# Edge-list staging moved from VectorE to ScalarE, selection reading the int16 destination table directly, and a narrower slot-table scan

A Trainium2 kernel in raw Bass, reviewed for correctness before it was run.

## The reference

~~~python
import numpy as np
import jax
import jax.numpy as jnp
def _softmax(x, axis=-1):
    return jax.nn.softmax(x, axis=axis)
def _gelu(x):
    return jax.nn.gelu(x, approximate=True)
def _silu(x):
    return jax.nn.silu(x)
def _sigmoid(x):
    return jax.nn.sigmoid(x)
def _layernorm(x, axis=-1, eps=1e-05):
    m = jnp.mean(x, axis=axis, keepdims=True)
    v = jnp.var(x, axis=axis, keepdims=True)
    return (x - m) / jnp.sqrt(v + eps)
def _scatter_add(tgt, idx, src, axis=0):
    return tgt.at[idx].add(src)
def _segment_sum(src, seg, n):
    return jax.ops.segment_sum(src, seg, n)
kernel_name = 'mk_gnn_ffn_d1_gnn_r8_e6b54f'
def setup_inputs(seed: int=0):
    np.random.seed(seed)
    _w = jnp.asarray
    def _rec_inputs():
        import jax
        import jax.numpy as jnp
        _gk = jax.random.key(seed)
        x = -0.0006008 + 1.001 * jax.random.normal(jax.random.fold_in(_gk, 1), (6250, 256), jnp.float32)
        src = jax.random.randint(jax.random.fold_in(_gk, 2), (100000,), 0, 6250, jnp.int32)
        dst = jax.random.randint(jax.random.fold_in(_gk, 3), (100000,), 0, 6250, jnp.int32)
        _o = jnp.argsort(dst, stable=True)
        src = src[_o]
        dst = dst[_o]
        return (x, src, dst)
    x, src, dst = _rec_inputs()
    def _L0_gnn_setup():
        import jax, jax.numpy as jnp
        import numpy as np
        N_NODES = 1250
        N_EDGES = 40000
        D_IN = 256
        D_OUT = 256
        key = jax.random.key(seed)
        k1, k2, k3, k4 = jax.random.split(key, 4)
        x = jax.random.normal(k1, (N_NODES, D_IN), dtype=jnp.float32)
        edge_index = jax.random.randint(k2, (2, N_EDGES), 0, N_NODES, dtype=jnp.int64)
        weight = jax.random.normal(k3, (2 * D_IN, D_OUT), dtype=jnp.float32) / np.sqrt(2 * D_IN)
        bias = jax.random.normal(k4, (D_OUT,), dtype=jnp.float32)
        return {'x': x, 'edge_index': edge_index, 'weight': weight, 'bias': bias}
    _L0_gnn_all = _L0_gnn_setup()
    _L0_gnn_in = {k: v for k, v in _L0_gnn_all.items() if k in ('weight', 'bias')}
    del _L0_gnn_all
    def _L0_ffn_setup():
        import math
        import jax, jax.numpy as jnp
        import numpy as np
        CAPACITY_FACTOR = 1.25
        key = jax.random.key(seed)
        ks = jax.random.split(key, 5)
        B, L, D, F, E = (8, 1024, 256, 1024, 8)
        h = jax.random.normal(ks[0], (B, L, D), dtype=jnp.float32)
        gate_w = jax.random.normal(ks[1], (D, E), dtype=jnp.float32) * 0.02
        gate_b = jnp.zeros((E,), dtype=jnp.float32)
        w1 = jax.random.normal(ks[2], (E, D, F), dtype=jnp.float32) * (1.0 / math.sqrt(D))
        b1 = jnp.zeros((E, F), dtype=jnp.float32)
        w2 = jax.random.normal(ks[3], (E, F, D), dtype=jnp.float32) * (1.0 / math.sqrt(F))
        b2 = jnp.zeros((E, D), dtype=jnp.float32)
        return {'h': h, 'gate_w': gate_w, 'gate_b': gate_b, 'w1': w1, 'b1': b1, 'w2': w2, 'b2': b2}
    _L0_ffn_all = _L0_ffn_setup()
    _L0_ffn_in = {k: v for k, v in _L0_ffn_all.items() if k in ('gate_w', 'gate_b', 'w1', 'b1', 'w2', 'b2')}
    del _L0_ffn_all
    return {'x': x, 'src': src, 'dst': dst, 'L0_gnn_weight': _L0_gnn_in['weight'], 'L0_gnn_bias': _L0_gnn_in['bias'], 'L0_ffn_gate_w': _L0_ffn_in['gate_w'], 'L0_ffn_gate_b': _L0_ffn_in['gate_b'], 'L0_ffn_w1': _L0_ffn_in['w1'], 'L0_ffn_b1': _L0_ffn_in['b1'], 'L0_ffn_w2': _L0_ffn_in['w2'], 'L0_ffn_b2': _L0_ffn_in['b2']}
def reference(x, src, dst, L0_gnn_weight, L0_gnn_bias, L0_ffn_gate_w, L0_ffn_gate_b, L0_ffn_w1, L0_ffn_b1, L0_ffn_w2, L0_ffn_b2):
    import jax
    import jax.numpy as jnp
    def _L0_gnn_ref(x, edge_index, weight, bias):
        import jax, jax.numpy as jnp
        import numpy as np
        N_NODES = 1250
        N_EDGES = 40000
        D_IN = 256
        D_OUT = 256
        n = x.shape[0]
        src, dst = (edge_index[0], edge_index[1])
        summed = jax.ops.segment_sum(x[src], dst, num_segments=n)
        deg = jax.ops.segment_sum(jnp.ones_like(src, dtype=x.dtype), dst, num_segments=n)
        agg = summed / jnp.maximum(deg, 1.0)[:, None]
        out = jnp.concatenate([x, agg], axis=-1) @ weight
        out = out / jnp.linalg.norm(out, axis=-1, keepdims=True)
        return out + bias
    def _L0_ffn_ref(h, gate_w, gate_b, w1, b1, w2, b2):
        import math
        import jax, jax.numpy as jnp
        import numpy as np
        CAPACITY_FACTOR = 1.25
        B, L, D = h.shape
        E = gate_w.shape[1]
        T = B * L
        C = max(1, math.ceil(CAPACITY_FACTOR * T / E))
        x = h.reshape(T, D)
        logits = x @ gate_w + gate_b
        probs = jax.nn.softmax(logits, axis=-1)
        idx = jnp.argmax(probs, axis=-1)
        prb = jnp.take_along_axis(probs, idx[:, None], axis=1)[:, 0]
        one_hot = jax.nn.one_hot(idx, E, dtype=jnp.float32)
        pos = (jnp.cumsum(one_hot, axis=0) * one_hot).sum(-1).astype(jnp.int32) - 1
        kept = pos < C
        pos_safe = jnp.where(kept, pos, C)
        buf = jnp.zeros((E, C, D), dtype=h.dtype).at[idx, pos_safe].set(x, mode='drop')
        hmid = jax.nn.relu(jnp.einsum('ecd,edf->ecf', buf, w1) + b1[:, None, :])
        ybuf = jnp.einsum('ecf,efd->ecd', hmid, w2) + b2[:, None, :]
        pos_g = jnp.minimum(pos, C - 1)
        y_tok = ybuf[idx, pos_g] * (prb * kept)[:, None]
        y = y_tok.reshape(B, L, D)
        y = jnp.nan_to_num(y, nan=0.0, posinf=10000.0, neginf=-10000.0)
        return y
    edge_index = jnp.stack([src, dst])
    x = x + _L0_gnn_ref(_layernorm(x, axis=-1), edge_index, L0_gnn_weight, L0_gnn_bias)
    x = x + _L0_ffn_ref(_layernorm(x, axis=-1)[None], L0_ffn_gate_w, L0_ffn_gate_b, L0_ffn_w1, L0_ffn_b1, L0_ffn_w2, L0_ffn_b2)[0]
    return x
_drawn_inputs = setup_inputs
def setup_inputs(seed=0):
    import zlib
    import numpy as np
    out = dict(_drawn_inputs(seed))
    spreads = {'L0_ffn_gate_b': (0.0, 0.1), 'L0_ffn_b1': (0.0, 0.8), 'L0_ffn_b2': (0.0, 0.8)}
    factors = {}
    for name, (base, spread) in spreads.items():
        noise = np.random.default_rng([zlib.crc32(name.encode()), seed]).standard_normal(out[name].shape)
        drawn = base * np.exp(spread * noise) if base else spread * noise
        out[name] = jnp.asarray(drawn.astype(out[name].dtype))
    for name, factor in factors.items():
        out[name] = (out[name] * factor).astype(out[name].dtype)
    return out
~~~

## The kernel before

This version passed the check below.

Parts that the change does not touch are left out, as marked.

~~~python
import numpy as np
import concourse.bass as bass
from concourse import mybir
from contextlib import ExitStack
FP32 = mybir.dt.float32
BF16 = mybir.dt.bfloat16
I32 = mybir.dt.int32
I16 = mybir.dt.int16
ALU = mybir.AluOpType
ACT = mybir.ActivationFunctionType
AX = mybir.AxisListType.X
P = 128
N = 6250
D = 256
E_EDGES = 100000
NB = -(-N // P)
LAST = N - (NB - 1) * P
TQ = 4
QE = TQ * P
QH = 98
NQ = 2 * QH
QS = 4
FULLQ = E_EDGES // QE
TAIL = E_EDGES - FULLQ * QE
PAD_DST = 16383
NPART = 3
XG = 7
NG = NB // XG
EX = 8
F = 1024
JF = F // P
KD = D // P
CAP = -(-5 * N // (4 * EX))
CH = -(-CAP // P)
SLOTS = CH * P
ROW = 260
C_OFF, C_RSTD, C_GATE, C_NODE = D, D + 1, D + 2, D + 3
EPS = 1e-5
AW = D + 1
TRIPS = NQ // QS
C0 = EX
TABW = 2 * TRIPS + 6
NSLOTS = 2 * TRIPS + EX * CH + 6
RV = EX + 1
DISP_ROWS = EX * SLOTS + P
FAR = 1 << 20
def gnn_moe_layer(nc, x, src, dst, gnn_w, gnn_b, gate_w, gate_b, w1, b1, w2, b2, out):
    ds = bass.ds
    parts_d = nc.dram_tensor("parts_d", (N, NPART * D), BF16, kind="Internal").ap()
    disp_d = nc.dram_tensor("disp_d", (DISP_ROWS, ROW), FP32, kind="Internal").ap()
    ctx = ExitStack()
    with ctx:
        def sb(name, shape, dt):
            return ctx.enter_context(nc.sbuf_tensor(name, shape, dt))
        def pb(name, shape):
            return ctx.enter_context(nc.psum_tensor(name, shape, FP32))
        def sem(name):
            return ctx.enter_context(nc.semaphore(name))
        w1_sb = sb("w1_sb", [P, KD, EX * F], FP32)
        w2_sb = sb("w2_sb", [P, JF, EX * D], FP32)
        acc = sb("acc", [P, NB * AW], FP32)
        ring = sb("ring", [P, 2 * TQ, NPART * D], BF16)
        dst_t = sb("dst_t", [P, NQ + 3, TQ], I16)
        src_t = sb("src_t", [P, NQ + 3, TQ], I16)
        idx = sb("idx", [P, QS * TQ], I32)
        dst_q = sb("dst_q", [P, QS, TQ], FP32)
        sel = sb("sel", [P, 2, TQ, P], BF16)
        ident = sb("ident", [P, P], FP32)
        tri = sb("tri", [P, P], BF16)
        ones = sb("ones", [P, P], BF16)
        ones_bf = sb("ones_bf", [P, 1], BF16)
        lane = sb("lane", [P, P], BF16)
        block0 = sb("block0", [P, NB], FP32)
        node_id = sb("node_id", [P, NB], FP32)
        rev = sb("rev", [P, EX], FP32)
        rev9 = sb("rev9", [P, EX], FP32)
        off1 = sb("off1", [P, NB], FP32)
        rstd1 = sb("rstd1", [P, NB], FP32)
        gw_sb = sb("gw_sb", [P, 2 * KD, D], FP32)
        gb_sb = sb("gb_sb", [P, D], FP32)
        gatew_sb = sb("gatew_sb", [P, KD, EX], FP32)
        gateb_sb = sb("gateb_sb", [P, EX], FP32)
        b1_t = sb("b1_t", [P, EX * JF], FP32)
        qtab = sb("qtab", [1, NQ + QS, 2], I16)
        ntab = sb("ntab", [1, TABW], I16)
        valid = sb("valid", [P, TABW], FP32)
        ctab = sb("ctab", [1, NSLOTS, 2], I16)
        ends = sb("ends", [1, 2], I16)
        last_f = sb("last_f", [1, 1], FP32)
        seen = sb("seen", [P, EX], FP32)
        taken = sb("taken", [1, EX], FP32)
        xb = sb("xb", [P, D], FP32)
# ... lines 93 to 104 left out
        hid = sb("hid", [P, F], FP32)
        hid_t = sb("hid_t", [P, JF, P], FP32)
        xc_t = hid_t[:, 0:KD, :]
        node_i = sb("node_i", [P, 1], I32)
# ... lines 109 to 112 left out
        XW = XG * D
# ... lines 114 to 122 left out
        dst_m = carve(w2_flat, at + 8 * QE, 2 * QE)
        b1_r = w1_flat[0:EX * JF, 7 * XW:7 * XW + P]
        qmm = carve(w2_flat, at + 10 * QE, 4)
        qmi = carve(w2_flat, at + 10 * QE + 8, 4).bitcast(I32)
# ... lines 127 to 132 left out
        ps_q = [pb(f"ps_q{i}", [P, 512]) for i in range(2)]
        ps_a = pb("ps_a", [P, 4, P])
        ps_b = pb("ps_b", [P, 512])
        ps_h = pb("ps_h", [P, F])
        ps_t = pb("ps_t", [P, JF, P])
        stage_clear = sem("stage_clear")
        stage_in = sem("stage_in")
# ... lines 140 to 154 left out
        stage_f = sem("stage_f")
        edges_t = sem("edges_t")
        edges_copied = sem("edges_copied")
        qblocks = sem("qblocks")
        qrow = sem("qrow")
# ... lines 160 to 214 left out
        def _(sp):
# ... lines 216 to 230 left out
            for dram, staged in ((dst, dst_i), (src, src_i)):
                sp.dma_start(staged[0:QH, 0:QE],
                             dram[0:QH * QE].rearrange("(p e) -> p e", e=QE)).then_inc(stage_in, 16)
                sp.dma_start(staged[0:FULLQ - QH, QE:2 * QE],
                             dram[QH * QE:FULLQ * QE].rearrange("(p e) -> p e", e=QE)).then_inc(stage_in, 16)
                sp.dma_start(staged[FULLQ - QH:FULLQ - QH + 1, QE:QE + TAIL],
                             dram[FULLQ * QE:E_EDGES].rearrange("(p e) -> p e", p=1)).then_inc(stage_in, 16)
            sp.dma_start(b1_r, b1.rearrange("e (j p) -> (e j) p", p=P)).then_inc(b1_in, 16)
            load_x(2)
            sp.wait_ge(consts, 1)
            sp.dma_start(disp_d.rearrange("(t p) c -> p t c", p=P),
                         row[:, :].rearrange("p (a c) -> p a c", a=1).to_broadcast((P, DISP_ROWS // P, ROW))
                         ).then_inc(x1_out, 16)
            for g in range(NG):
# ... lines 245 to 258 left out
            sp.wait_ge(valid_ready, 1)
            sp.wait_ge(edges_copied, 5)
            sp.sem_inc(sp_turn, 1)
            def load_weights(e, half):
# ... lines 263 to 267 left out
                else:
                    for j in range(0, JF, 4):
                        sp.dma_start(w2_sb[:, j:j + 4, ds(e * D, D)],
                                     w2[ds(e, 1), j * P:(j + 4) * P, :].rearrange("e (j p) f -> p (e j) f", p=P)
# ... lines 272 to 290 left out
            def load_ys(t):
# ... lines 292 to 296 left out
                sp.dma_start(ys[:, :], disp_d[ds(first, P), :]).then_inc(ys_in, 16)
                sp.dma_start(b2_b[:, :], b2[ds(e, 1), :].to_broadcast((P, D))).then_inc(ys_in, 16)
            def trip(t, node=True, chunk=True, known=None, rows=P, next_known=None, next_rows=P, next_node=True,
                     weights=False, prev=True):
# ... lines 301 to 354 left out
        def _(pool):
# ... lines 356 to 383 left out
            pool.affine_select(out=tri[:, :], in_=tri[:, :], compare_op=ALU.is_ge, fill=0.0,
                               base=0, pattern=[[1, P]], channel_multiplier=-1).then_inc(consts, 1)
            for view, dram in ((gb_sb[:, :], gnn_b.rearrange("(a n) -> a n", a=1).to_broadcast((P, D))),
                               (gateb_sb[:, :], gate_b.rearrange("(a n) -> a n", a=1).to_broadcast((P, EX))),
                               (gw_sb[:, :, :], gnn_w.rearrange("(k p) n -> p k n", p=P)),
                               (gatew_sb[:, :, :], gate_w.rearrange("(k p) n -> p k n", p=P))):
                pool.dma_start(view, dram).then_inc(const_in, 16)
            AC = NB * AW // NG
# ... lines 392 to 405 left out
            def gather(t, k, half):
                free = pool.snap((t * QS + k) * TQ + 2 * half + 2)
                turn = pool.snap(t * QS + (k + 1))
                pool.wait_ge(idx_ready, turn)
                pool.wait_ge(ring_free, free)
                pool.sem_inc(pool_turn, 1)
                for j in (2 * half, 2 * half + 1):
                    pool.indirect_dma_start(
                        ring[:, (k % 2) * TQ + j, :], None, parts_d[:, :],
                        bass.IndirectOffsetOnAxis(ap=idx[:, k * TQ + j:k * TQ + j + 1], axis=0)
                    ).then_inc(gathered[(2 * k + half) % 4], 16)
            def dispatch(t, rows=P):
# ... lines 418 to 428 left out
            def trip(t, quads=True, prev=True, chunk=True, rows=P):
                for k in range(QS):
                    for half in range(2):
                        if quads:
# ... lines 433 to 456 left out
            pool.wait_ge(res_out, 16 * (pool.snap(t_reg) - C0 + 1))
        @block.scalar
        def _(act):
            def rsqrt_start(to, of, tmp):
                act.activation(tmp, of, ACT.Ln)
                act.drain()
                return act.activation(to, tmp, ACT.Exp, scale=-0.5)
            act.preload_act_table_set("natural_log_exp_and_others")
            act.wait_ge(consts, 1)
            for g in range(NG):
                s = g % 2
                act.wait_ge(var1_ready, g + 1)
                o = (g % 2) * 2 * XG
                rsqrt_start(nt1[:, o + XG:o + 2 * XG], mv1[:, o + 1:o + 2 * XG:2], nt1[:, o:o + XG]
                            ).then_inc(ln1_ready, 1)
                view = parts[s][:, :].rearrange("p (b k d) -> p b k d", k=NPART, d=D)
                act.wait_ge(xn_ready, g + 1)
                if g >= 2:
                    act.wait_ge(parts_out[s], 16 * (g // 2))
                act.activation(view[:, :, 0, :],
                               xn[s][:, :].bitcast(BF16).rearrange("p (b d t) -> p b d t", d=D, t=2)[:, :, :, 1],
                               ACT.Copy)
                act.wait_ge(r1_ready, g + 1)
                act.activation(view[:, :, 1, :],
                               r1[s][:, :].bitcast(BF16).rearrange("p (b d t) -> p b d t", d=D, t=2)[:, :, :, 1],
                               ACT.Copy).then_inc(hi_copied, 1)
            blk = act.alloc_register("node_block")
            code = [act.alloc_register(n) for n in ("chunk_row", "chunk_expert")]
            last, end, t_reg = (act.alloc_register(n) for n in ("last_node_slot", "chunk_end", "slot"))
            def prepare_node(t, known=None):
                act.wait_ge(xb_in, 16 * (t + 1))
                act.wait_ge(deg_ready, t + 1)
                act.activation(cat[:, 0:D], xb[:, :], ACT.Identity, scale=rstd1[:, ds(known, 1)],
                               bias=off1[:, ds(known, 1)])
                act.activation(cat[:, D:2 * D], acc[:, ds(known * AW, D)], ACT.Identity, scale=sm[:, 21:22]
                               ).then_inc(cat_ready, 1)
            def trip(t, node=True, prev=True, chunk=True, known=None):
                c = chunks(t)
                if node and known is None:
                    act.load([blk], ntab[0:1, ds(t, 1)])
                    known = act.snap(blk, min_val=0, max_val=NB - 2)
                if prev:
                    act.wait_ge(xl_ps, t + 1)
                    act.activation(cat_t[:, 0:KD, :], ps_a[:, 0:KD, :], ACT.Copy).then_inc(xlt_ready, 1)
                if node:
                    prepare_node(t, known)
                if chunk:
                    act.wait_ge(xs_in, 16 * c)
                    act.activation(hid[:, 0:D], xs[:, 0:D], ACT.Identity, scale=xs[:, C_RSTD:C_RSTD + 1],
                                   bias=xs[:, C_OFF:C_OFF + 1]).then_inc(xc_ready, 1)
                    act.load(code, ctab[0:1, ds(t, 1), :])
                    e = act.snap(code[1], min_val=0, max_val=EX - 1)
                if node:
                    act.wait_ge(cat_ps, t + 1)
                    act.activation(cat_t[:, :, :], ps_a[:, :, :], ACT.Copy).then_inc(catt_ready, 1)
                if chunk:
                    act.wait_ge(xc_ps, c)
                    act.activation(xc_t, ps_t[:, 0:KD, :], ACT.Copy).then_inc(xct_ready, 1)
                if prev:
                    act.wait_ge(logit_ready, t + 1)
                    act.activation(g8[:, 1, :], g8[:, 0, :], ACT.Exp, bias=sm[:, 16:17],
                                   accum_out=sm[:, 17:18]).then_inc(exp_ready, 1)
                if node:
                    act.wait_ge(z_ready, t + 1)
                    act.activation(hid_t[:, KD:2 * KD, :], ps_a[:, 0:KD, :], ACT.Square,
                                   accum_out=sm[:, 0:1])
                    act.drain()
                    rsqrt_start(sm[:, 2:3], sm[:, 0:1], sm[:, 1:2]).then_inc(norm_ready, 1)
                if chunk:
                    for h in range(2):
                        act.wait_ge(hid_ps, 2 * c - 1 + h)
                        act.activation(hid[:, h * 512:(h + 1) * 512], ps_h[:, h * 512:(h + 1) * 512],
                                       ACT.Copy).then_inc(hid_ready, 1)
                if chunk:
                    for h in range(2):
                        act.wait_ge(hidt_ps, 2 * c - 1 + h)
                        for j in range(h * 4, h * 4 + 4):
                            done = act.activation(hid_t[:, j, :], ps_t[:, j, :], ACT.Relu,
                                                  bias=b1_t[:, ds(e * JF + j, 1)])
                        done.then_inc(hidt_ready, 1)
                if node:
# ... lines 538 to 562 left out
        def _(pe):
            pe.sem_inc(ring_free, 2 * TQ)
            pe.sem_inc(xl_ps, 1)
            pe.sem_inc(y_ready, 1)
            pe.sem_inc(visit_done, 2)
            pe.wait_ge(consts, 1)
            pe.wait_ge(stage_f, 1)
            for m, staged in enumerate((dst_f, src_f)):
                for h in range(2):
                    if m or h:
                        pe.wait_ge(edges_copied, 2 * m + h)
                    for j in range(TQ):
                        last = pe.transpose(ps_a[:, j, 0:QH], staged[0:QH, h * QE + j * P:h * QE + (j + 1) * P],
                                            ident[0:QH, 0:QH])
                    last.then_inc(edges_t, 1)
            pe.wait_ge(b1_in, 16)
            pe.wait_ge(edges_copied, 4)
            pe.transpose(ps_a[:, 0, 0:EX * JF], b1_r, ident[0:EX * JF, 0:EX * JF]).then_inc(edges_t, 1)
            pe.wait_ge(qblocks, 1)
            for m in range(4):
                last = pe.matmul(ps_b[0:1, m * QH:(m + 1) * QH], qmf[0:QH, m:m + 1], ident[0:QH, 0:QH],
                                 start=True, stop=True)
            last.then_inc(qrow, 1)
# ... lines 586 to 590 left out
            pe.reg_mov(n, 0)
            regs = [pe.alloc_register(f"quad_blocks{i}") for i in range(2 * QS)]
            code = [pe.alloc_register(m) for m in ("chunk_row", "chunk_expert")]
            last, end, t_reg = (pe.alloc_register(m) for m in ("last_node_slot", "chunk_end", "slot"))
            pe.wait_ge(qtab_ready, 2)
            def visit(t, k, s, final, between=()):
                ps = ps_q[s]
                for j in range(TQ):
                    if j % 2 == 0:
                        pe.wait_ge(gathered[(2 * k + j // 2) % 4], 32 * (2 * t + k // 2 + 1))
                    for part in range(NPART):
                        mm = pe.matmul(ps[:, 0:D], sel[:, s, j, :],
                                       ring[:, (k % 2) * TQ + j, part * D:(part + 1) * D],
                                       start=(j == 0 and part == 0), stop=(j == TQ - 1 and part == NPART - 1),
                                       skip_group_check=True)
                    if final:
                        mm.then_inc(ring_free, 1)
                    mm = pe.matmul(ps[:, D:AW], sel[:, s, j, :], ones_bf[:, :], start=False,
                                   stop=(j == TQ - 1), skip_group_check=True)
                    if j == TQ - 1:
                        mm.then_inc(visit_done, 1)
                    if j < len(between):
# ... lines 613 to 625 left out
            def trip(t, quads=True, node=True, prev=True, chunk=True, rows=P):
# ... lines 627 to 631 left out
                def load_quads():
                    pe.load(regs, qtab[0:1, ds(t * QS + QS, QS), :])
                def cat_transposes():
                    pe.wait_ge(cat_ready, t + 1)
                    for k in range(2 * KD):
                        last_ = pe.transpose(ps_a[:, k, :], cat[:, k * P:(k + 1) * P], ident[:, :])
                    last_.then_inc(cat_ps, 1)
                def xc_transposes():
# ... lines 640 to 643 left out
                def linear(h):
                    if h == 0:
                        pe.wait_ge(catt_ready, t + 1)
                    for k in (2 * h, 2 * h + 1):
                        last_ = pe.matmul(ps_a[:, 0:KD, :], cat_t[:, k, :], gw_sb[:, k, :],
                                          start=(k == 0), stop=(k == 2 * KD - 1))
                    if h == 1:
# ... lines 651 to 664 left out
                def down(js):
                    for j in js:
# ... lines 667 to 672 left out
                        last_ = pe.matmul(ps_b[:, 0:D], hid_t[:, j, :], w2_sb[:, j, ds(expert[0] * D, D)],
                                          start=(j == 0), stop=(j == JF - 1))
                    if js[-1] == JF - 1:
                        last_.then_inc(y_ready, 1)
                def xl_transposes():
                    pe.wait_ge(xl_ready, t + 1)
                    for k in range(KD):
                        last_ = pe.transpose(ps_a[:, k, :], cat[:, D + k * P:D + (k + 1) * P], ident[:, :])
                    last_.then_inc(xl_ps, 1)
                def gate():
# ... lines 683 to 700 left out
                plan = [[steps((prev, gate), (chunk, load_expert)),
# ... lines 702 to 712 left out
                        [steps((quads, load_quads), (chunk, down, (2, 3))),
                         steps((chunk, down, (4, 5))),
                         steps((chunk, down, (6, 7))),
                         steps((node, xl_transposes))]]
                for k in range(QS):
                    if quads:
                        quad(t, k, plan[k])
                    else:
                        for step in plan[k]:
                            step()
            pe.load(regs, qtab[0:1, 0:QS, :])
            with pe.Fori(0, C0) as t:
                trip(t, chunk=False)
            pe.wait_ge(weights_in, 16 * EX * (KD + JF // 4))
            with pe.Fori(C0, TRIPS) as t:
                trip(t)
# ... lines 729 to 741 left out
        def _(dve):
            def newton(to, v, r, tmp):
                dve.tensor_tensor(tmp, v, r, ALU.mult)
                dve.drain()
# ... lines 746 to 748 left out
                dve.drain()
                return dve.tensor_tensor(to, tmp, r, ALU.mult)
            def half_newton(v, r, to):
                dve.scalar_tensor_tensor(out=to, in0=v, scalar=r, in1=r, op0=ALU.mult, op1=ALU.mult)
                dve.drain()
                return dve.tensor_scalar(to, to, -0.5, 1.5, ALU.mult, ALU.add)
            dve.sem_inc(acc_done, 1)
            def edge_lists():
                dve.memset(src_t[:, NQ:NQ + 3, :], 0)
                dve.memset(dst_t[:, NQ:NQ + 3, :], PAD_DST)
                dve.memset(ps_q[1][:, 0:AW], 0.0)
                dve.wait_ge(stage_in, 16 * 6)
                dve.tensor_copy(dst_f[0:QH, :], dst_i[0:QH, :])
                dve.tensor_copy(src_f[0:QH, :], src_i[0:QH, :]).then_inc(stage_f, 1)
                dve.drain()
                dve.scalar_tensor_tensor(out=dst_m[0:QH, :], in0=dst_f[0:QH, :], scalar=float(N), in1=dst_f[0:QH, :],
                                         op0=ALU.is_lt, op1=ALU.mult)
                dve.drain()
                dve.tensor_reduce(qmm[0:QH, 0:2], dst_f[0:QH, :].rearrange("p (h e) -> p h e", h=2), AX, ALU.min)
                dve.tensor_reduce(qmm[0:QH, 2:4], dst_m[0:QH, :].rearrange("p (h e) -> p h e", h=2), AX, ALU.max)
                dve.drain()
                dve.tensor_copy(qmi[0:QH, :], qmm[0:QH, :])
                dve.drain()
                dve.tensor_scalar(qmi[0:QH, :], qmi[0:QH, :], 7, None, ALU.logical_shift_right)
                dve.drain()
                dve.tensor_copy(qmf[0:QH, :], qmi[0:QH, :]).then_inc(qblocks, 1)
                for m, to in enumerate((dst_t, src_t)):
                    for h in range(2):
                        dve.wait_ge(edges_t, 2 * m + h + 1)
                        dve.tensor_copy(to[:, h * QH:(h + 1) * QH, :].rearrange("p q j -> p j q"),
                                        ps_a[:, :, 0:QH]).then_inc(edges_copied, 1)
                dve.wait_ge(edges_t, 5)
                dve.tensor_copy(b1_t[:, :], ps_a[:, 0, 0:EX * JF]).then_inc(edges_copied, 1)
                dve.wait_ge(qrow, 1)
                dve.memset(qtab[0:1, NQ:NQ + QS, :], 0)
                dve.tensor_copy(qtab[0:1, 0:NQ, :].rearrange("o q m -> o m q"),
                                ps_b[0:1, 0:4 * QH].rearrange("o (m q) -> o m q", m=2)).then_inc(qtab_ready, 1)
            def slot_tables():
                count, ta, tb, tc = tabs
                dve.memset(ta[:, :], float(NB))
                dve.drain()
                dve.tensor_reduce(ta[:, 0:TRIPS], ps_b[0:1, 0:NQ].rearrange("o (u k) -> o u k", k=QS), AX, ALU.min)
                dve.drain()
                cur, other = ta, tb
                step = 1
                while step < TRIPS:
                    dve.tensor_tensor(other[:, 0:2 * TABW - step], cur[:, 0:2 * TABW - step], cur[:, step:2 * TABW],
                                      ALU.min)
                    dve.tensor_copy(other[:, 2 * TABW - step:2 * TABW], cur[:, 2 * TABW - step:2 * TABW])
                    dve.drain()
                    cur, other = other, cur
                    step *= 2
                dve.memset(tc[:, 0:2], 0.0)
                dve.tensor_copy(tc[:, 2:TABW], cur[:, 1:TABW - 1])
                dve.drain()
                dve.tensor_tensor(ta[:, 0:TABW], tc[:, 0:TABW], count[:, 0:TABW], ALU.subtract)
                dve.drain()
                cur, other = ta, tb
                step = 1
                while step < TABW:
                    dve.tensor_tensor(other[:, step:TABW], cur[:, step:TABW], cur[:, 0:TABW - step], ALU.min)
                    dve.tensor_copy(other[:, 0:step], cur[:, 0:step])
                    dve.drain()
                    cur, other = other, cur
                    step *= 2
                dve.memset(other[:, 0:1], 0.0)
                dve.tensor_tensor(other[:, 1:TABW], cur[:, 0:TABW - 1], count[:, 0:TABW - 1], ALU.add)
                dve.drain()
                dve.tensor_copy(ntab[:, :], other[:, 0:TABW])
                dve.tensor_scalar(last_f[:, :], other[:, TRIPS + 1:TRIPS + 2], -1.0, float(TRIPS + NB), ALU.mult, ALU.add)
                dve.tensor_tensor(tc[:, 0:TABW - 1], other[:, 1:TABW], other[:, 0:TABW - 1], ALU.subtract)
                dve.memset(tc[:, TABW - 1:TABW], 0.0)
                dve.drain().then_inc(vrow, 1)
                dve.tensor_copy(ends[:, 0:1], last_f[:, :]).then_inc(qtab_ready, 1)
                dve.wait_ge(valid_ps, 1)
# ... lines 824 to 826 left out
                dve.memset(ps_b[:, 0:D], 0.0)
                dve.memset(ps_a[:, :, :], 0.0)
            def stats(g):
                s = g % 2
# ... lines 831 to 846 left out
                x_g = xin[g % 3][:, :].rearrange("p (b d) -> p b d", d=D)
                if g + 1 < NG:
                    stats(g + 1)
                dve.wait_ge(ln1_ready, g + 1)
                newton(rstd1[:, g * XG:(g + 1) * XG], mv1[:, o + 1:o + 2 * XG:2], nt1[:, o + XG:o + 2 * XG],
                       nt1[:, o:o + XG])
                dve.drain()
                if g >= 2:
                    dve.wait_ge(hi_copied, g - 1)
                    dve.wait_ge(low_done, g - 1)
                for b in range(XG):
                    c = g * XG + b
                    mm = dve.tensor_scalar(xn_g[:, b, :], x_g[:, b, :], mv1[:, o + 2 * b:o + 2 * b + 1], rstd1[:, c:c + 1],
                                           ALU.subtract, ALU.mult)
                mm.then_inc(xn_ready, 1)
                dve.scalar_tensor_tensor(out=off1[:, g * XG:(g + 1) * XG], in0=mv1[:, o:o + 2 * XG:2], scalar=-1.0,
                                         in1=rstd1[:, g * XG:(g + 1) * XG], op0=ALU.mult, op1=ALU.mult)
                dve.drain().then_inc(xin_used, 1)
                dve.tensor_tensor(r1[s][:, :], xn[s][:, :],
                                  xn[s][:, :].bitcast(BF16).rearrange("p (d t) -> p d t", t=2)[:, :, 1],
                                  ALU.subtract).then_inc(r1_ready, 1)
                if g == 1:
                    edge_lists()
                if g == 2:
                    slot_tables()
            dve.wait_ge(consts, 1)
            def quad_rows(q, k):
                dve.tensor_copy(dst_q[:, k, :], dst_t[:, ds(q, 1), :])
                dve.tensor_copy(idx[:, k * TQ:(k + 1) * TQ], src_t[:, ds(q, 1), :]).then_inc(idx_ready, 1)
            def select(k, s, b):
                dve.scalar_tensor_tensor(
                    out=sel[:, s, :, :], in0=lane[:, :].rearrange("p (j m) -> p j m", j=1).to_broadcast((P, TQ, P)),
                    scalar=block0[:, ds(b, 1)],
                    in1=dst_q[:, k, :].rearrange("p (j m) -> p j m", m=1).to_broadcast((P, TQ, P)),
                    op0=ALU.add, op1=ALU.is_equal).then_inc(sel_ready, 1)
            def add(s, b):
                to = acc[:, ds(b * AW, AW)]
                dve.tensor_tensor(to, to, ps_q[s][:, 0:AW], ALU.add).then_inc(acc_done, 1)
            n = dve.alloc_register("visits")
            b = dve.alloc_register("visit_block")
            pending = dve.alloc_register("pending_block")
            regs = [dve.alloc_register(f"quad_blocks{i}") for i in range(2 * QS)]
            dve.reg_mov(n, 0)
            dve.reg_mov(pending, 0)
            for q in range(3):
                quad_rows(q, q)
            dve.drain()
            blk = dve.alloc_register("node_block")
            last, end, t_reg = (dve.alloc_register(m) for m in ("last_node_slot", "chunk_end", "slot"))
            def select_quad(k):
                dve.reg_mov(b, regs[2 * k])
                with dve.While(lambda: dve.snap(b) < dve.snap(regs[2 * k + 1])):
                    to = dve.snap(b, min_val=0, max_val=NB - 1)
                    dve.drain()
                    dve.wait_ge(visit_done, dve.snap(n) + 2)
                    select(k, (k + 1) % 2, to)
                    add((k + 1) % 2, dve.snap(pending, min_val=0, max_val=NB - 1))
                    dve.reg_mov(pending, b)
                    dve.reg_add(n, n, 1)
                    dve.reg_add(b, b, 1)
                to = dve.snap(b, min_val=0, max_val=NB - 1)
                dve.drain()
                dve.wait_ge(visit_done, dve.snap(n) + 1)
                select(k, k % 2, to)
            def add_last(t, k):
                dve.wait_ge(visit_done, dve.snap(n) + 2)
                add((k + 1) % 2, dve.snap(pending, min_val=0, max_val=NB - 1))
                dve.reg_mov(pending, b)
                dve.reg_add(n, n, 1)
                quad_rows(t * QS + k + 3, (k + 3) % QS)
            def block_of(t, known):
                if known is None:
                    dve.load([blk], ntab[0:1, ds(t, 1)])
                    return dve.snap(blk, min_val=0, max_val=NB - 2)
                return known
            def prepare_node(t, known=None):
                c = block_of(t, known)
                dve.tensor_copy(sm[:, 26:27], node_id[:, ds(c, 1)])
                dve.tensor_scalar(sm[:, 21:22], acc[:, ds(c * AW + D, 1)], 1.0, None, ALU.max)
                dve.drain()
                dve.reciprocal(sm[:, 21:22], sm[:, 21:22]).then_inc(deg_ready, 1)
            def chains(*steps):
                steps = [list(c) for c in steps if c]
                for r in range(max([len(c) for c in steps], default=0)):
                    if r:
                        dve.drain()
                    for c in steps:
                        if r < len(c):
                            c[r]()
            def nothing():
# ... lines 937 to 954 left out
            def new_row(t):
# ... lines 956 to 961 left out
                dve.wait_ge(disp_out, 16 * (t + 1))
                dve.scalar_tensor_tensor(out=row[:, 0:D], in0=ps_a[:, 0:KD, :].rearrange("p k d -> p (k d)"), scalar=sm[:, 4:5], in1=xb[:, :],
                                         op0=ALU.mult, op1=ALU.add)
                dve.tensor_copy(row[:, C_NODE:C_NODE + 1], sm[:, 26:27])
# ... lines 966 to 1037 left out
                    if node:
                        dve.wait_ge(cat_ps, t + 1)
                    dve.wait_ge(y_ready, c)
                    dve.wait_ge(ys_in, 32 * c)
                    dve.tensor_tensor(y[:, :], ps_b[:, 0:D], b2_b[:, :], ALU.add).then_inc(y_read, 1)
                def s1():
                    dve.tensor_scalar(y[:, :], y[:, :], ys[:, C_GATE:C_GATE + 1], None, ALU.mult)
                def s2():
                    dve.tensor_scalar(lim, y[:, :], -1e4, 1e4, ALU.max, ALU.min)
                    dve.tensor_tensor(keep, y[:, :], y[:, :], ALU.is_equal)
                def s3():
                    dve.tensor_tensor(lim, lim, keep, ALU.mult)
                def s4():
                    dve.tensor_scalar(keep.bitcast(I32), y[:, :], 0.0, 0.0, ALU.mult, ALU.is_equal)
                def s5():
                    dve.copy_predicated(lim, keep.bitcast(I32), y[:, :])
                    dve.tensor_copy(node_i[:, :], ys[:, C_NODE:C_NODE + 1])
                def s6():
                    dve.tensor_tensor(ys[:, 0:D], lim, ys[:, 0:D], ALU.add)
                def s7():
                    dve.sem_inc(res_ready, 1)
                return [s0, s1, s2, s3, s4, s5, s6, s7]
            def trip(t, quads=True, node=True, prev=True, chunk=True, next_node=True, next_known=None):
                if quads:
                    dve.wait_ge(cat_ready, t + 1)
                    add_last(t, 0)
                    select_quad(1)
                chains(route(t) if prev else [], choose(t, whole=prev) if chunk else [])
                if quads:
                    add_last(t, 1)
                    select_quad(2)
                chains(result(t, node) if chunk else [],
                       ([nothing] * 3 if chunk else []) + finish_row(t) if prev else [])
                if quads:
                    add_last(t, 2)
                    select_quad(3)
                    dve.load(regs, qtab[0:1, ds(t * QS + QS, QS), :])
                if node:
                    new_row(t)
                if quads:
                    add_last(t, 3)
                if node:
                    normalise_row(t)
                if quads:
                    select_quad(0)
                if node and next_node:
                    prepare_node(t + 1, next_known)
            dve.wait_ge(x1_out, 16)
            dve.wait_ge(const_in, 16 * 4)
            prepare_node(0)
            dve.load(regs, qtab[0:1, 0:QS, :])
            select_quad(0)
            with dve.Fori(0, C0) as t:
                trip(t, chunk=False)
            with dve.Fori(C0, TRIPS) as t:
                trip(t)
            dve.drain()
            dve.wait_ge(visit_done, dve.snap(n) + 2)
            add((NQ - 1) % 2, dve.snap(pending, min_val=0, max_val=NB - 1))
            dve.drain()
            dve.load([last], ends[0:1, 0:1])
            dve.reg_mov(t_reg, TRIPS)
            with dve.While(lambda: dve.snap(t_reg) + 1 < dve.snap(last)):
                trip(dve.snap(t_reg, min_val=TRIPS, max_val=TABW - 4), quads=False)
                dve.reg_add(t_reg, t_reg, 1)
            trip(dve.snap(t_reg, min_val=TRIPS, max_val=TABW - 4), quads=False, next_known=NB - 1)
            dve.reg_add(t_reg, t_reg, 1)
            trip(dve.snap(t_reg, min_val=TRIPS, max_val=TABW - 3), quads=False, next_node=False)
            dve.reg_add(t_reg, t_reg, 1)
            trip(dve.snap(t_reg, min_val=TRIPS, max_val=TABW - 2), quads=False, node=False)
            dve.reg_add(t_reg, t_reg, 1)
            dve.drain()
            dve.tensor_scalar(g8[0:1, 4, :], seen[0:1, :], float(CAP), float(P - 1), ALU.min, ALU.add)
            dve.drain()
            dve.tensor_copy(left_i[:, :], g8[0:1, 4, :])
            dve.drain()
            dve.tensor_scalar(left_i[:, :], left_i[:, :], 7, None, ALU.logical_shift_right)
            dve.drain()
# ... lines 1116 to 1132 left out
_INS = ["x", "src", "dst", "L0_gnn_weight", "L0_gnn_bias", "L0_ffn_gate_w", "L0_ffn_gate_b",
        "L0_ffn_w1", "L0_ffn_b1", "L0_ffn_w2", "L0_ffn_b2"]
def kernel(**inputs):
# ... lines 1136 to 1139 left out
    for name in _INS:
        a = np.ascontiguousarray(inputs[name])
        arrays[f"in_{name}"] = a
        args.append(nc.dram_tensor(f"in_{name}", a.shape, mybir.dt.from_np(a.dtype), kind="ExternalInput").ap())
    args.append(nc.dram_tensor("out_0", (N, D), FP32, kind="ExternalOutput").ap())
# ... lines 1145 to 1148 left out
~~~

## The change

The change takes work off VectorE. ScalarE now evacuates the five transposed edge and bias blocks from `ps_a` into `dst_t`, `src_t` and `b1_t`. The one-hot selection compares against the int16 `dst_t` row of the current quad, so the fp32 copy `dst_q` and its per-quad `tensor_copy` are dropped. The suffix-minimum scan in `slot_tables` runs over `TABW` columns instead of twice that.

~~~diff
--- before.py
+++ after.py
@@ -62,9 +62,8 @@
         ring = sb("ring", [P, 2 * TQ, NPART * D], BF16)
         dst_t = sb("dst_t", [P, NQ + 3, TQ], I16)
         src_t = sb("src_t", [P, NQ + 3, TQ], I16)
         idx = sb("idx", [P, QS * TQ], I32)
-        dst_q = sb("dst_q", [P, QS, TQ], FP32)
         sel = sb("sel", [P, 2, TQ, P], BF16)
         ident = sb("ident", [P, P], FP32)
         tri = sb("tri", [P, P], BF16)
         ones = sb("ones", [P, P], BF16)
@@ -479,8 +478,16 @@
                 act.wait_ge(r1_ready, g + 1)
                 act.activation(view[:, :, 1, :],
                                r1[s][:, :].bitcast(BF16).rearrange("p (b d t) -> p b d t", d=D, t=2)[:, :, :, 1],
                                ACT.Copy).then_inc(hi_copied, 1)
+                if g == 1:
+                    for m, to in enumerate((dst_t, src_t)):
+                        for h in range(2):
+                            act.wait_ge(edges_t, 2 * m + h + 1)
+                            act.activation(to[:, h * QH:(h + 1) * QH, :].rearrange("p q j -> p j q"),
+                                           ps_a[:, :, 0:QH], ACT.Copy).then_inc(edges_copied, 1)
+                    act.wait_ge(edges_t, 5)
+                    act.activation(b1_t[:, :], ps_a[:, 0, 0:EX * JF], ACT.Copy).then_inc(edges_copied, 1)
             blk = act.alloc_register("node_block")
             code = [act.alloc_register(n) for n in ("chunk_row", "chunk_expert")]
             last, end, t_reg = (act.alloc_register(n) for n in ("last_node_slot", "chunk_end", "slot"))
             def prepare_node(t, known=None):
@@ -771,15 +778,8 @@
                 dve.drain()
                 dve.tensor_scalar(qmi[0:QH, :], qmi[0:QH, :], 7, None, ALU.logical_shift_right)
                 dve.drain()
                 dve.tensor_copy(qmf[0:QH, :], qmi[0:QH, :]).then_inc(qblocks, 1)
-                for m, to in enumerate((dst_t, src_t)):
-                    for h in range(2):
-                        dve.wait_ge(edges_t, 2 * m + h + 1)
-                        dve.tensor_copy(to[:, h * QH:(h + 1) * QH, :].rearrange("p q j -> p j q"),
-                                        ps_a[:, :, 0:QH]).then_inc(edges_copied, 1)
-                dve.wait_ge(edges_t, 5)
-                dve.tensor_copy(b1_t[:, :], ps_a[:, 0, 0:EX * JF]).then_inc(edges_copied, 1)
                 dve.wait_ge(qrow, 1)
                 dve.memset(qtab[0:1, NQ:NQ + QS, :], 0)
                 dve.tensor_copy(qtab[0:1, 0:NQ, :].rearrange("o q m -> o m q"),
                                 ps_b[0:1, 0:4 * QH].rearrange("o (m q) -> o m q", m=2)).then_inc(qtab_ready, 1)
@@ -791,11 +791,11 @@
                 dve.drain()
                 cur, other = ta, tb
                 step = 1
                 while step < TRIPS:
-                    dve.tensor_tensor(other[:, 0:2 * TABW - step], cur[:, 0:2 * TABW - step], cur[:, step:2 * TABW],
+                    dve.tensor_tensor(other[:, 0:TABW - step], cur[:, 0:TABW - step], cur[:, step:TABW],
                                       ALU.min)
-                    dve.tensor_copy(other[:, 2 * TABW - step:2 * TABW], cur[:, 2 * TABW - step:2 * TABW])
+                    dve.tensor_copy(other[:, TABW - step:TABW], cur[:, TABW - step:TABW])
                     dve.drain()
                     cur, other = other, cur
                     step *= 2
                 dve.memset(tc[:, 0:2], 0.0)
@@ -869,16 +869,17 @@
                     edge_lists()
                 if g == 2:
                     slot_tables()
             dve.wait_ge(consts, 1)
+            dve.wait_ge(edges_copied, 5)
             def quad_rows(q, k):
-                dve.tensor_copy(dst_q[:, k, :], dst_t[:, ds(q, 1), :])
                 dve.tensor_copy(idx[:, k * TQ:(k + 1) * TQ], src_t[:, ds(q, 1), :]).then_inc(idx_ready, 1)
-            def select(k, s, b):
+            def select(q, s, b):
                 dve.scalar_tensor_tensor(
                     out=sel[:, s, :, :], in0=lane[:, :].rearrange("p (j m) -> p j m", j=1).to_broadcast((P, TQ, P)),
                     scalar=block0[:, ds(b, 1)],
-                    in1=dst_q[:, k, :].rearrange("p (j m) -> p j m", m=1).to_broadcast((P, TQ, P)),
+                    in1=dst_t[:, ds(q, 1), :].rearrange("p q j -> p (q j)").rearrange("p (j m) -> p j m", m=1)
+                    .to_broadcast((P, TQ, P)),
                     op0=ALU.add, op1=ALU.is_equal).then_inc(sel_ready, 1)
             def add(s, b):
                 to = acc[:, ds(b * AW, AW)]
                 dve.tensor_tensor(to, to, ps_q[s][:, 0:AW], ALU.add).then_inc(acc_done, 1)
@@ -892,23 +893,25 @@
                 quad_rows(q, q)
             dve.drain()
             blk = dve.alloc_register("node_block")
             last, end, t_reg = (dve.alloc_register(m) for m in ("last_node_slot", "chunk_end", "slot"))
-            def select_quad(k):
+            def select_quad(t, k):
                 dve.reg_mov(b, regs[2 * k])
                 with dve.While(lambda: dve.snap(b) < dve.snap(regs[2 * k + 1])):
                     to = dve.snap(b, min_val=0, max_val=NB - 1)
+                    q = dve.snap(t * QS + k, min_val=0, max_val=NQ)
                     dve.drain()
                     dve.wait_ge(visit_done, dve.snap(n) + 2)
-                    select(k, (k + 1) % 2, to)
+                    select(q, (k + 1) % 2, to)
                     add((k + 1) % 2, dve.snap(pending, min_val=0, max_val=NB - 1))
                     dve.reg_mov(pending, b)
                     dve.reg_add(n, n, 1)
                     dve.reg_add(b, b, 1)
                 to = dve.snap(b, min_val=0, max_val=NB - 1)
+                q = dve.snap(t * QS + k, min_val=0, max_val=NQ)
                 dve.drain()
                 dve.wait_ge(visit_done, dve.snap(n) + 1)
-                select(k, k % 2, to)
+                select(q, k % 2, to)
             def add_last(t, k):
                 dve.wait_ge(visit_done, dve.snap(n) + 2)
                 add((k + 1) % 2, dve.snap(pending, min_val=0, max_val=NB - 1))
                 dve.reg_mov(pending, b)
@@ -1060,34 +1063,34 @@
             def trip(t, quads=True, node=True, prev=True, chunk=True, next_node=True, next_known=None):
                 if quads:
                     dve.wait_ge(cat_ready, t + 1)
                     add_last(t, 0)
-                    select_quad(1)
+                    select_quad(t, 1)
                 chains(route(t) if prev else [], choose(t, whole=prev) if chunk else [])
                 if quads:
                     add_last(t, 1)
-                    select_quad(2)
+                    select_quad(t, 2)
                 chains(result(t, node) if chunk else [],
                        ([nothing] * 3 if chunk else []) + finish_row(t) if prev else [])
                 if quads:
                     add_last(t, 2)
-                    select_quad(3)
+                    select_quad(t, 3)
                     dve.load(regs, qtab[0:1, ds(t * QS + QS, QS), :])
                 if node:
                     new_row(t)
                 if quads:
                     add_last(t, 3)
                 if node:
                     normalise_row(t)
                 if quads:
-                    select_quad(0)
+                    select_quad(t + 1, 0)
                 if node and next_node:
                     prepare_node(t + 1, next_known)
             dve.wait_ge(x1_out, 16)
             dve.wait_ge(const_in, 16 * 4)
             prepare_node(0)
             dve.load(regs, qtab[0:1, 0:QS, :])
-            select_quad(0)
+            select_quad(dve.snap(n), 0)
             with dve.Fori(0, C0) as t:
                 trip(t, chunk=False)
             with dve.Fori(C0, TRIPS) as t:
                 trip(t)
~~~

## The check

The check is the build for the chip, then a run in the instruction-level simulator with its race detector on. The run must end, and the outputs must be finite and agree with the reference within bounds. The ways it can end:

A. it passes
B. a data race: two accesses to the same memory (SBUF, PSUM or DRAM) that nothing orders, a PSUM bank conflict among them
C. a semaphore race: a wait that different increments can meet, or an increment or clear that is not ordered with a wait and can change what the wait sees
D. deadlock or hang: instructions wait on each other for ever, whether the build finds the cycle, the simulator stops, or the run times out
E. NaN or inf turns up in an output or on the way
F. wrong values: finite, but they differ from the reference by more than the check allows
G. a read of memory that was never written or still holds another tile's data, or an access out of bounds
H. the build refuses the kernel: no space, an operand or instruction that the hardware rules do not allow, or a check of the builder such as low-precision accumulation
I. the chip stops the program with an error

## The review, before the run

**Setup handshake.** PE transposes into `ps_a`, increments `edges_t`, and waits `edges_copied >= 2m+h` before each reuse. ScalarE waits `edges_t` 1 to 4 and then 5. It increments `edges_copied` once per copy, five in all. Both semaphores keep a single producer engine, and SP's `wait_ge(edges_copied, 5)` keeps its count.

**Deadlock.** ScalarE blocks inside g == 1 after its `hi_copied`. Its inputs `xn_ready` 2 and `r1_ready` 2 are issued by VectorE before `edge_lists()`. PE needs `stage_f` and later `qblocks`, and both come before VectorE's `wait_ge(qrow, 1)`. The chain stage_f, PE, ScalarE, PE, qrow has no back edge. ScalarE's next wait, `var1_ready` 3, comes from `stats(2)`, which VectorE issued before blocking. No cycle.

**`ps_a`, the least obvious ordering.** `slot_tables()` ends with `dve.memset(ps_a[:, :, :], 0.0)`, while VectorE's new `wait_ge(edges_copied, 5)` stands only after the whole g loop. `qrow` does not cover the bias copy, because PE reaches it after `edges_copied >= 4`. What closes this is `dve.wait_ge(ln1_ready, g + 1)` at g == 2. ScalarE raises `ln1_ready` to 3 only in its own g == 2 pass, after the bias copy in program order. `rsqrt_start` also places `act.drain()` before the `Exp` that carries the increment. The read is therefore finished before the memset. While ScalarE copies the bias, PE may write `ps_b`, which is another bank.

**`dst_t`, `src_t`, `b1_t`.** ScalarE writes quads 0..195. VectorE's memsets cover 196..198, so the two are disjoint. VectorE waits for all five copies before `quad_rows` and `select`. `b1_t` is now written and read on ScalarE, with drains from g = 2..6 in between. The weight DMAs over the staging area still wait on `valid_ready` and `edges_copied`. Those order PE's reads of `dst_f`, `src_f` and `b1_r`, and VectorE's reductions.

**Quad index.** The old code filled slot 0 with quad `t*QS+4` in `add_last(t, 1)` and used it in the closing `select_quad(0)`. The new call `select_quad(t + 1, 0)` reads the same quad. For k = 1..3, `t*QS+k` matches what `add_last(t-1, k+1)` had loaded, or the initial three rows. The maximum is 49*4 = 196 = `NQ`, a padded row inside the 199 allocated. The first call uses `dve.snap(n)` with n = 0. It is a snapshot, so later `reg_add` on `n` does not move it. `q` is snapped separately inside and after the `While`, so a loop that runs zero times leaves nothing undefined.

**Access pattern and dtype.** Merging a size-1 q dimension of step 4 with j of 4 is legal. Dynamic slices are already rearranged and broadcast elsewhere, although on DRAM. The VectorE page of the Trainium skill says integers are converted to fp32 and are exact below 2^24. Node ids up to 6271 and `PAD_DST` 16383 compare exactly. ScalarE's Copy of integral fp32 values to int16 is exact as well. All operands start at partition 0.

**Scan.** Only columns 0..48 of `ta` hold data; the rest are 49. For i >= TABW - step (at least 72) both sides of the old minimum were 49, so the first 104 columns are unchanged. Six swaps leave the result in `ta`. The shown later reads stay within `TABW`, so the now unwritten upper half of `tb` is not read.

**Rings and counts.** `idx_ready` still gets one increment per `quad_rows`. The waits for `sel`, `acc`, `visit_done` and the gather are untouched. With `dst_q` gone, a same-engine read-after-write disappears and SBUF use falls.

**Least trust:** builder acceptance of a `scalar_tensor_tensor` mixing bf16, int16 and an fp32 pointer scalar with two register-held addresses, and of an int16 activation output. Close relatives of both forms are already in the kernel.

A 0.88, B 0.04, C 0.01, D 0.01, E 0.005, F 0.02, G 0.01, H 0.02, I 0.005

Forecast: A

## The result

The version passed the check.

## Which parts matter

Each of these was run through the same check:

- the change without its part at lines 66 to 483 (from `dst_q = sb("dst_q", [P, QS, TQ], FP32)`) of the kernel before: deadlocked ("DeadlockException: Deadlock detected! / simulate(): machine quiescent with 38 timeline(s) still parked — deadlock: /   core 0 I-1065: parked on SemWait { wait: SyncWait { sync_type: semaphore, id: 114, ant_name: Some("xn_ready"), wait_mode: sem_ge_imm, wait_value: Some(3), wait_reg: None }, receive_overhead_ns: 4 }")
- the change without its part at lines 775 to 797 (from `for m, to in enumerate((dst_t, src_t)):`) of the kernel before: failed with a data race ("PsumBankConflict: PSUM bank conflict (core 0): DVE READ(ps_a) and the earlier PE WRITE(ps_a) both use PSUM bank 2, partitions 0-31, and nothing orders them: the earlier instruction is PE instruction #12 and engine DVE is only synchronized with PE instructions through #4. Two engines may not access one 2048-byte PSUM bank within the same 32-partition quadrant at the same time, reads included and whether or not their bytes overlap (here partitions 0-127 on PE and 0-127 on DVE): the bank is one single-ported RAM per partition and the hardware does not arbit")

## Why

**One engine must copy the edge lists, and exactly one does.** PE transposes four edge blocks into `ps_a`, with `TQ` transposes each. Before each reuse it waits with `pe.wait_ge(edges_copied, 2 * m + h)`, and before the bias block with `pe.wait_ge(edges_copied, 4)`. Those values are right only if each block raises `edges_copied` once. The change adds five increments on ScalarE and removes five on VectorE. Two runs with a part left out decide that both halves are needed.

- **Without the ScalarE copies** nothing in the code shown raises `edges_copied`.
  - In code order, PE stands at its wait for `edges_copied` 1, and its increment of `qrow` comes later. VectorE stands in `edge_lists()` at g == 1, at `dve.wait_ge(qrow, 1)`. The third `xn_ready` increment comes after that, at g == 2.
  - ScalarE's `act.wait_ge(xn_ready, g + 1)` at g == 2 therefore waits for VectorE, VectorE for PE, and PE for a copy that no longer exists.
  - The tool reports a park on `xn_ready` with value 3. It prints one of 38 parked timelines and does not name the engine; the rest of the chain is read from the code.
- **Without the VectorE removal** both engines copy, so one block can raise `edges_copied` twice and ScalarE alone can drive PE on.
  - The tool reports "DVE READ(ps_a) and the earlier PE WRITE(ps_a)", with VectorE synchronised only through an earlier PE instruction. A late VectorE copy of a block that PE has since overwritten fits this.
  - That run also restored the wide scan, but a read of `ps_a` is not in the scan.

**Why ScalarE does not block the ring of waits.** At g == 1 it has passed `xn_ready` 2 and `r1_ready` 2, both issued by VectorE before `edge_lists()`. Had the new block stood at g == 2, it would sit behind `xn_ready` 3 while VectorE waited on `qrow`, closing the same circle (not run).

**`ps_a` after the copies.** `slot_tables()` ends with `dve.memset(ps_a[:, :, :], 0.0)`, and the new `dve.wait_ge(edges_copied, 5)` comes only after the loop. The memset is ordered by `dve.wait_ge(ln1_ready, g + 1)` at g == 2. ScalarE raises `ln1_ready` to 3 after the bias copy in program order, with `act.drain()` between.

**The tables.** The new wait on `edges_copied` stands before `quad_rows` and `select`, so VectorE reads `dst_t` and `src_t` only after ScalarE has written them. Whether this wait is needed beside `ln1_ready` is not run.

**The quad index.** The closing call `select_quad(t + 1, 0)` reads quad 4t+4, which `add_last(t, 1)` also put into slot 0 of `idx`. Passing `t` there would match the gathered rows against another quad's destinations and give finite wrong sums (not run). The largest index is 49 * 4 = 196 = `NQ`, inside the 199 columns and on the `PAD_DST` fill.

**The scan.** `TABW` is 104, and only columns 0 to 48 of `ta` hold data; the rest hold 49. A suffix minimum moves values only towards lower columns, so the first 104 columns are unchanged.

**Not settled.** No run isolates the scan, the new `select` operand or the added wait. The pass shows only that they work together on the checked inputs.

## On a chip

The edges' source and destination node numbers now go through a ScalarE Copy from fp32 PSUM to int16 SBUF, so a value off by one unit would gather or select the wrong row. The Trainium skill's page on ScalarE activation LUTs says a plain copy runs there and gives budgets for related simple functions, but it states nothing about Copy being exact into int16; the simulator pass leaves that open. Nothing shown measures whether moving the work saves time.

## The review in hindsight

The forecast was right. The deciding step was to refuse `qrow` as cover for the bias copy ("`qrow` does not cover the bias copy") and to find the order in `dve.wait_ge(ln1_ready, g + 1)` with `act.drain()` before the increment. The walk "stage_f, PE, ScalarE, PE, qrow" likewise closed the deadlock question, and the deadlock of the first left-out run fits that chain breaking.

Two statements were loose. For k = 1..3 the review said the quad matches "what `add_last(t-1, k+1)` had loaded, or the initial three rows". That holds for k = 1 and 2. For k = 3 the row comes from `add_last(t, 0)`, which loads quad 4t+3 in the same trip; in trip 0 it is not among the three initial rows. The conclusion stands.

The review also said of the mixed-dtype select and the int16 activation output that "Close relatives of both forms are already in the kernel". The shown code has int16 written by `tensor_copy`, but no activation that writes int16 and no earlier `scalar_tensor_tensor` with an int16 input.

## What to carry to other kernels

When a PSUM evacuation moves to another engine, check that the old copies and their increments are gone and the new ones are there. One half without the other gave a deadlock in one run and a PSUM bank conflict in the other. Place the new waits against every wait the receiving engine already passes, and follow the chain back to the engine that now waits for it. Then look for later writes to the same bank by the old engine, since the copies they must follow are now on another engine.
